# A change to a kernel

A Trainium2 kernel in raw Bass. Each change is traced through the code before it is run; then its result is given, and at the end why.

## The inputs

From the reference program:

~~~python
kernel_name = 'mk_recurrent_d1_jaxref_r8_84aeb4'
_drawn_inputs = setup_inputs
def setup_inputs(seed: int=0):
    np.random.seed(seed)
    _w = jnp.asarray
    def _L0_attn_setup():
        import jax, jax.numpy as jnp
        import numpy as np
        H = 512
        D = 1024
        N = 16
        K = 4
        R = 32
        BATCH = 1
        L = 256
        EPS = 1e-06
        def _rmsnorm(x, w):
            return x * jax.lax.rsqrt(jnp.mean(x * x, axis=-1, keepdims=True) + EPS) * w
        key = jax.random.key(seed)
        ks = jax.random.split(key, 10)
        s = 0.02
        return {'hidden_states': jax.random.normal(ks[0], (BATCH, L, H), jnp.float32), 'W_in': jax.random.normal(ks[1], (2 * D, H), jnp.float32) * s, 'conv_w': jax.random.normal(ks[2], (D, K), jnp.float32) * s, 'conv_b': jax.random.normal(ks[3], (D,), jnp.float32) * s, 'Wx': jax.random.normal(ks[4], (R + 2 * N, D), jnp.float32) * s, 'dt_ln_w': jnp.ones((R,), jnp.float32), 'b_ln_w': jnp.ones((N,), jnp.float32), 'c_ln_w': jnp.ones((N,), jnp.float32), 'Wdt': jax.random.normal(ks[5], (D, R), jnp.float32) * s, 'dt_bias': jax.random.normal(ks[6], (D,), jnp.float32) * s, 'A': -jnp.exp(jax.random.normal(ks[7], (D, N), jnp.float32) * 0.5), 'D_param': jnp.ones((D,), jnp.float32), 'W_out': jax.random.normal(ks[8], (H, D), jnp.float32) * s}
    _L0_attn_in = _L0_attn_setup()
    def _L0_ffn_setup():
        import jax, jax.numpy as jnp
        import numpy as np
        HIDDEN = 512
        INTER = 1376
        key = jax.random.key(seed)
        k0, k1, k2, k3 = jax.random.split(key, 4)
        scale_h = 1.0 / np.sqrt(HIDDEN)
        scale_i = 1.0 / np.sqrt(INTER)
        return {'x': jax.random.normal(k0, (4, 32, HIDDEN), dtype=jnp.float32), 'w_gate': jax.random.normal(k1, (INTER, HIDDEN), dtype=jnp.float32) * scale_h, 'w_up': jax.random.normal(k2, (INTER, HIDDEN), dtype=jnp.float32) * scale_h, 'w_down': jax.random.normal(k3, (HIDDEN, INTER), dtype=jnp.float32) * scale_i}
    _L0_ffn_in = _L0_ffn_setup()
    _d = {'L0_attn_hidden_states': _L0_attn_in['hidden_states'], 'L0_attn_W_in': _L0_attn_in['W_in'], 'L0_attn_conv_w': _L0_attn_in['conv_w'], 'L0_attn_conv_b': _L0_attn_in['conv_b'], 'L0_attn_Wx': _L0_attn_in['Wx'], 'L0_attn_dt_ln_w': _L0_attn_in['dt_ln_w'], 'L0_attn_b_ln_w': _L0_attn_in['b_ln_w'], 'L0_attn_c_ln_w': _L0_attn_in['c_ln_w'], 'L0_attn_Wdt': _L0_attn_in['Wdt'], 'L0_attn_dt_bias': _L0_attn_in['dt_bias'], 'L0_attn_A': _L0_attn_in['A'], 'L0_attn_D_param': _L0_attn_in['D_param'], 'L0_attn_W_out': _L0_attn_in['W_out'], 'L0_ffn_w_gate': _L0_ffn_in['w_gate'], 'L0_ffn_w_up': _L0_ffn_in['w_up'], 'L0_ffn_w_down': _L0_ffn_in['w_down']}
    _x0 = _d['L0_attn_hidden_states']
    _d['L0_attn_hidden_states'] = jax.random.normal(jax.random.fold_in(jax.random.key(seed), 1), (4, 512, 512), dtype=_x0.dtype)
    del _x0
    return _d
def setup_inputs(seed=0):
    import zlib
    import numpy as np
    out = dict(_drawn_inputs(seed))
    spreads = {'L0_attn_dt_ln_w': (1.0, 0.2),
     'L0_attn_b_ln_w': (1.0, 0.2),
     'L0_attn_c_ln_w': (1.0, 0.2),
     'L0_attn_D_param': (1.0, 0.2)}
    factors = {}
    for name, (base, spread) in spreads.items():
        noise = np.random.default_rng([zlib.crc32(name.encode()), seed]).standard_normal(out[name].shape)
        drawn = base * np.exp(spread * noise) if base else spread * noise
        out[name] = jnp.asarray(drawn.astype(out[name].dtype))
    for name, factor in factors.items():
        out[name] = (out[name] * factor).astype(out[name].dtype)
    return out
~~~

## The kernel

This version passes the check below. Parts that the changes do not touch are left out, as marked.

~~~python
import numpy as np
import concourse.bass as bass
from concourse import mybir
from concourse.alu_op_type import AluOpType as ALU
from contextlib import ExitStack
NB, T, H, D, N, R, KC, I = 4, 512, 512, 1024, 16, 32, 4, 1376
P = 128
KH, KD, KI, TC = H // P, D // P, -(-I // P), T // P
HF = 2
JH = KD // HF
UNITS = N * HF
SLOTS = 2 * UNITS
# ... lines 13 to 20 stand in the diff
FFN0, GATE1, OUT0, U0, DOWN0, GATE0 = 0, 11, 13, 17, 21, 27
ENTRIES = 29
TAIL_DOWN, TAIL_OUT = 29, 35
FIRST = [U0, U0 + 1, U0 + 2, U0 + 3, GATE0, GATE0 + 1]
# ... lines 25 to 36 left out
           55: (3, range(0, 3)), 56: (3, range(3, 6)), 57: (3, range(6, 9)), 58: (3, range(9, 11))}
DOWN_BANK, DOWN_SILU = (1, 1, 0, 1), {43: 0, 48: 1, 57: 2, 62: 3}
U_BANK, GATE0_BANK = (2, 0), (2, 0, 1, 2)
# ... lines 40 to 46 stand in the diff
    jobs = [(FFN0 + t, shift(first) + Q_FFN + 2 * t) for t in range(KI)]
    jobs += [(GATE1 + e, shift(first) + Q_GATE1 + 2 * e) for e in range(2)]
    jobs = [(k, q, q + 1) for k, q in jobs]
# ... lines 50 to 60 left out
for first in (True, False):
    OFF[first] = [(u, c) for u in range(UNITS) for c in handed_over(u, first)]
    OFF_ADDS[first] = [(u, c) for u, c in OFF[first] if u % N > 0]
    ON[first] = [(u, c) for u in range(UNITS) for c in range(TC) if (u, c) not in OFF[first]]
def total(acts, b):
    return 0 if isinstance(b, int) and b == 0 else b * len(acts[False]) + len(acts[True]) - len(acts[False])
def done_by(acts, b, u, c):
    return total(acts, b) + len([a for a in acts[isinstance(b, int) and b == 0] if a <= (u, c)])
# ... lines 69 to 73 left out
    before = max(r for r in range(s - SLOTS, s) if dbu_buffer(r % SLOTS) == dbu_buffer(s))
# ... lines 75 to 77 left out
def load_order(first, last):
    acts = [(2 * i + 0.5, "row", i) for i in range(UNITS - (B_RING if last else 0))]
    if not last:
        acts += [(S_Z0 + 3.5, "b_rows", 0)]
# ... lines 82 to 88 left out
        used += [(down_done(d) + 2.7, DOWN0 + d) for d in range(6)]
    acts += [(t, "used", k) for t, k in used]
    jobs = split_order(first)
# ... lines 92 to 98 stand in the diff
        after["row", 25] = "x_last"
    if not first:
        after["used", OUT0] = "xres"
        after["row", 20] = "store"
    return [(what, k, after.get((what, k))) for _, what, k in sorted(acts)]
def build(nc, x, w_ring, w_x, w_dt, conv_w, conv_b, a_par, d_par, ln_w, ident_d, out):
# ... lines 105 to 109 left out
    with ctx:
        def sb(name, shape, dtype=fp32):
            return ctx.enter_context(nc.sbuf_tensor("sb_" + name, shape, dtype))
        def ps(name):
            return ctx.enter_context(nc.psum_tensor(name, [P, T], fp32))
# ... lines 115 to 121 stand in the diff
        dpar = sb("dpar", [P, KD])
        lnw = sb("lnw", [P, F])
        ident = sb("ident", [P, P])
        half = sb("half", [P, 3 * TC])
        per = sb("per", [P, 2, 3 * TC])
        eps = sb("eps", [P, 2, 3 * TC])
        ring = sb("ring", [P, W_RING, 2, H])
        w_sp = sb("w_sp", [P, HI_RING, 2, 2, H], fp32r)
        w_hi, w_lo = w_sp[:, :, 0], w_sp[:, :, 1]
        x_hi = sb("x_hi", [P, KH, T], fp32r)
        x_lo = sb("x_lo", [P, KH, T], fp32r)
        un = sb("un", [P, KD, T])
        u = sb("u", [P, KD, T])
        delta = sb("delta", [P, KD, T])
        v = sb("v", [P, KD, T])
        sgate = sb("sgate", [P, KD, T])
# ... lines 138 to 144 stand in the diff
        yT = sb("yT", [P, TC, D])
        part = sb("part", [P, 2, H])
# ... lines 147 to 153 stand in the diff
        ms = sb("ms", [P, 3, TC, 3])
        pj = [ps(f"pj{i}") for i in range(4)]
        dA = [ps(f"dA{i}") for i in range(2)]
        hT = [ps(f"hT{i}") for i in range(H_BANKS)]
        cth = v[:, 0:2]
        first_ssm_bank = hT + dA
        first_u_bank = [hT[0]] + pj + pj[:3]
        first_z_bank = hT + pj[2:]
        tail_bank = dA + hT
        w_cache = nc.dram_tensor("w_cache", [N_SPLIT, P, 2, 2, H], fp32, kind="Internal").ap()
        b_dram = [nc.dram_tensor(f"b_rows{q}", [N, T], fp32, kind="Internal").ap() for q in range(HF)]
        const_in = sem("const_in")
        id_in = sem("id_in")
        x0_in = [sem(f"x0_in{t}") for t in range(TC)]
        init_done = sem("init_done")
# ... lines 169 to 181 left out
        hi_done = sem("hi_done")
        lo_done = sem("lo_done")
# ... lines 184 to 190 left out
        sq_done = sem("sq_done")
        ms_done = sem("ms_done")
        mse_done = sem("mse_done")
        rms_done = sem("rms_done")
        sw_done = sem("sw_done")
# ... lines 196 to 201 stand in the diff
        z_ps = sem("z_ps")
        za_done = sem("za_done")
        ze_done = sem("ze_done")
# ... lines 205 to 234 left out
        oT_ps = sem("oT_ps")
        o_done = sem("o_done")
        xr_in = sem("xr_in")
# ... lines 238 to 244 stand in the diff
            return isinstance(b, int) and b == NB - 1
        def place(b, k):
            if isinstance(b, int) and b == 0:
                return len(FIRST) + RING_FIRST.index(k)
            before = len(FIRST) + len(RING_FIRST)
# ... lines 250 to 252 left out
        def loaded(b, k):
            value = 16 * (place(b, k) // W_RING + 1)
            return value if isinstance(b, int) and b == 0 else (b - 1) * (16 * len(RING_MID) // W_RING) + value
        def cached(b, o):
            r = o % HI_RING
            if isinstance(b, int) and b == 0:
# ... lines 259 to 261 left out
        def split(k):
            return len(FIRST) + ORDINAL[k] + 1
# ... lines 264 to 267 left out
        def step_there(c, p):
            if p >= 2:
                return del_done, c * 2 + p + 1
            if isinstance(c, int) and c == 0:
# ... lines 272 to 278 left out
        block = ctx.enter_context(nc.Block())
        @block.sync
        def _(sp):
# ... lines 282 to 288 stand in the diff
                sp.dma_start(w_cache[o], w_sp[:, buf].bitcast(fp32)).then_inc(wc_out[buf], 16)
            for t in range(TC):
                sp.dma_start(xio[:, t, :], x[0, t * P:(t + 1) * P, :]).then_inc(x0_in[t], 16)
            for p in range(len(FIRST) + W_RING):
                if p >= W_RING:
                    sp.wait_ge(lo_done, p - W_RING + 1)
# ... lines 295 to 305 stand in the diff
                row(m)
            def sequence(b, first, last):
                def used(k):
                    if last and k >= U0:
                        sp.wait_ge(tail_ps, k - U0 + 1)
                    elif k in ORDINAL:
                        sp.wait_ge(lo_done, split(k))
                        keep(ORDINAL[k], ORDINAL[k] % HI_RING)
                    elif k < U0:
                        sp.wait_ge(op_ps, (b - 1) * KH + k - OUT0 + 1)
                    else:
                        sp.wait_ge(dn_ps, b * 3 * KH + 2 * (k - DOWN0) + 2)
# ... lines 318 to 326 left out
                def from_cache(o):
                    c = b + 1 if o < 2 else b
                    if o < 2:
                        sp.wait_ge(gt_ps, c * KD + 4 - 2 * o)
                    elif o < GATE1 + 2:
                        sp.wait_ge(fu_ps, b * KI + o - 1)
                    elif o < GATE1 + 4:
                        sp.wait_ge(gt_ps, b * KD + JH + 2 * (o - GATE1 - 2) + 2)
                    else:
                        if first:
                            for r in range(HI_RING):
                                sp.wait_ge(wc_out[r], 16 * (2 + len(range(r, min(o - 1, N_MADE), 2))))
                        sp.wait_ge(u_ps, (b + 1) * KD + 2 * (o - GATE1 - 4) + 2)
                    sp.dma_start(w_sp[:, o % HI_RING].bitcast(fp32), w_cache[o]).then_inc(wl_in[o % HI_RING], 16)
                for what, k, after in load_order(first, last):
                    if after == "x_last":
                        sp.wait_ge(out_dma, b * 16)
                    if what == "row":
                        if first and k == 0:
                            sp.wait_ge(dBu_first, 2)
                        else:
                            sp.wait_ge(*pairs_made(b, 2 * k + 2))
                        row(k + B_RING)
                    elif what == "used":
                        used(k)
# ... lines 352 to 362 stand in the diff
                    if after == "store":
                        sp.dma_start(rows(out, b - 1), xio[:, :, :]).then_inc(out_dma, 16)
                    if after == "x_last":
                        sp.dma_start(xio[:, :, :], rows(x, b)).then_inc(xr_in, 16)
            sequences(sequence)
            for c in range(TC):
                sp.wait_ge(o_done, (NB - 1) * TC + c + 1)
                sp.dma_start(out[NB - 1, c * P:(c + 1) * P, :], xio[:, c, :]).then_inc(out_dma, 16)
            sp.wait_ge(out_dma, (NB - 1 + TC) * 16)
        @block.scalar
        def _(act):
            act.dma_start(ident[:, :], ident_d).then_inc(id_in, 16)
# ... lines 375 to 377 left out
            def round_x(c, k, bank):
                act.wait_ge(xT_ps, c * KH + k + 1)
                nc.scalar.copy(x_hi[:, k, :], bank[:, :]).then_inc(xh_done, 1)
            def ln_apply(c, t):
                if t == 0:
                    act.wait_ge(ln_rstd, 2 * c + 2)
                nc.scalar.activation(xio[:, t, :], xio[:, t, :], ACT.Identity, bias=rstd[:, 2, t:t + 1],
                                     scale=rstd[:, 1, t:t + 1]).then_inc(xn_done, 1)
            def round_w(slot, buf):
                nc.scalar.copy(w_hi[:, buf], ring[:, slot]).then_inc(hi_done, 1)
# ... lines 388 to 394 left out
            def round_entry(b, o, k):
# ... lines 396 to 399 left out
                elif o < GATE1 + 2:
                    act.wait_ge(fu_ps, b * KI + o - 1)
                elif o < GATE1 + 4:
# ... lines 403 to 406 left out
            def first_tap(c, j, bank):
                act.wait_ge(u_ps, c * KD + j + 1)
                if not (isinstance(c, int) and c == 0):
                    act.wait_ge(v_done, c * PAIRS)
                    act.wait_ge(ud_done, (c - 1) * KD + j + 1)
                nc.scalar.activation(un[:, j, :], bank[:, :], ACT.Identity, bias=cb[:, j:j + 1],
                                     scale=cw[:, j, KC - 1:KC]).then_inc(tap0_done, 1)
# ... lines 414 to 416 left out
                    act.wait_ge(u_done, c * KD + j - 1)
                nc.scalar.activation(cth[:, j % 2, :], un[:, j, :], ACT.Tanh).then_inc(th_done, 1)
            def conv_plus1(c, j):
# ... lines 420 to 427 stand in the diff
            def apply_rms(c):
# ... lines 429 to 436 stand in the diff
                for t in range(TC):
                    taken = nc.scalar.activation(cs_act[:, t, :], ssm[:, t, R + N:F], ACT.Copy, scale=ms[:, 2, t, 2:3])
                taken.then_inc(csa_done, 1)
                act.wait_ge(csa_done, c + 1)
            def hand_dt(c, bank):
                act.wait_ge(dtT_ps, c + 1)
                if not (isinstance(c, int) and c == 0):
# ... lines 444 to 450 stand in the diff
                nc.scalar.activation(v[:, j, :], bank[:, :], ACT.Abs).then_inc(za_done, 1)
                act.wait_ge(za_done, evacuated(c, j))
                nc.scalar.activation(v[:, j, :], v[:, j, :], ACT.Exp, scale=-1.0).then_inc(ze_done, 1)
            def softplus_direct(c, j, bank):
                act.wait_ge(z_ps, c * KD + j + 1)
                nc.scalar.activation(v[:, j, :], bank[:, :], ACT.Exp).then_inc(ze_done, 1)
# ... lines 457 to 460 left out
            def gate_tanh(c, j, bank):
                act.wait_ge(gt_ps, c * KD + j + 1)
                nc.scalar.activation(sgate[:, j, :], bank[:, :], ACT.Tanh, scale=0.5).then_inc(gtt_done, 1)
# ... lines 464 to 469 left out
            act.wait_ge(const_in, N_CONST)
            act.wait_ge(half_done, 2)
            act.wait_ge(init_done, N_INIT)
            for j in range(KD + 1):
                if j < KD:
                    first_tap(0, j, first_u_bank[j])
                    if j % 2 == 1 and j // 2 + HI_RING < len(FIRST):
                        round_first(j // 2 + HI_RING)
                if j > 0:
# ... lines 479 to 487 stand in the diff
            hand_dt(0, dA[0])
            for p in range(2):
# ... lines 490 to 492 left out
                if p == 1:
                    act.wait_ge(del_done, 1)
                    for e in range(2):
                        nc.scalar.activation(dA[e][:, :], delta[:, e, :], ACT.Exp, scale=apar[:, e, 0:1]).then_inc(dA_done, 1)
                for j in (2 * p, 2 * p + 1):
                    softplus_log(0, j, delta)
            def sequence(b, first, last):
                def decay(s):
                    hf = s // UNITS
                    for e in range(2):
                        g = 2 * s + e
                        n, j = g // JH % N, hf * JH + g % JH
# ... lines 505 to 508 left out
                        nc.scalar.activation(dA[g % 2][:, :], delta[:, j, :], ACT.Exp,
                                             scale=apar[:, j, n:n + 1]).then_inc(dA_done, 1)
                q_ffn, q_gate1, q_xt = [q + shift(first) for q in (Q_FFN, Q_GATE1, Q_XT)]
                def side(s):
# ... lines 513 to 519 left out
                    if s % 2 == 0 and 0 <= t < KI:
# ... lines 521 to 523 left out
                        nc.scalar.activation(S[:, t, :], pj[2 * t % 3][:, :], ACT.Tanh, scale=0.5).then_inc(fth_done, 1)
# ... lines 525 to 544 left out
                    if 0 <= p < PAIRS:
                        if p == 0 and not first:
                            act.wait_ge(op_ps, b * KH)
                        for j in (2 * p, 2 * p + 1):
                            nc.scalar.activation(u[:, j, :], un[:, j, :], ACT.Copy,
                                                 scale=dpar[:, j:j + 1]).then_inc(ud_done, 1)
                    if last:
                        if s in (S_TAIL_DOWN[0] + 9, S_TAIL_DOWN[1] + 9):
# ... lines 553 to 555 left out
                            for c in (2 * m, 2 * m + 1):
                                nc.scalar.activation(gT[:, c, :], pj[c][:, :], ACT.Tanh, scale=0.5).then_inc(gth_done, 1)
# ... lines 558 to 574 left out
                    if s in DOWN_SILU:
# ... lines 576 to 579 left out
                        nc.scalar.activation(gT[:, e, :], pj[DOWN_BANK[e]][:, :], ACT.Tanh, scale=0.5).then_inc(gth_done, 1)
# ... lines 581 to 585 left out
                def take_state(i, c, carried):
# ... lines 587 to 589 left out
                    if n == 0:
                        if not first:
                            act.wait_ge(yb_ps, (b - 1) * KD + (hf + 1) * JH)
                        dst = yT[:, c, hf * JH * P:(hf + 1) * JH * P]
                    else:
# ... lines 595 to 599 left out
                        dst = part[:, (len(acts) - q) % 2, :]
                    nc.scalar.activation(dst, hT[c % H_BANKS][:, :], ACT.Copy, scale=cs_act[:, c, n:n + 1]).then_inc(ev_done, 1)
# ... lines 602 to 617 left out
        def _(pool):
            pool.wait_ge(init_done, N_INIT)
            def power_ln(c):
                pool.wait_ge(ln_stat, (c + 1) * TC)
                nc.gpsimd.tensor_tensor(mv[:, 0, :], stats[:, :, 1], stats[:, :, 4], ALU.add).then_inc(ln_aggr, 1)
                nc.gpsimd.tensor_tensor(mv[:, 1, :], stats[:, :, 1], stats[:, :, 4], ALU.subtract).then_inc(ln_aggr, 1)
# ... lines 624 to 647 left out
            def rest_w(slot, buf, count):
                pool.wait_ge(hi_done, count)
                nc.gpsimd.tensor_tensor(w_lo[:, buf], ring[:, slot], w_hi[:, buf].bitcast(fp32),
                                        ALU.subtract).then_inc(lo_done, 1)
            def conv_silu(c, j):
                pool.wait_ge(th1_done, c * KD + j + 1 if isinstance(c, int) and c == 0 else c * KD + j - 1)
# ... lines 654 to 665 left out
            def add_part(b, i, c, carried):
                acts = OFF_ADDS[isinstance(b, int) and b == 0 and not carried]
                q, hf = acts.index((i, c)), i // N
                done = done_before if carried else done_by
                pool.wait_ge(ev_done, done(OFF, b, i, c))
                before = [a for a in acts[:q] if a[1] == c and a[0] // N == hf]
                if i > 0 and c not in handed_over(i - 1, acts is OFF_ADDS[True]):
                    pool.wait_ge(y_done, done(ON, b, i - 1, c))
                elif before:
# ... lines 675 to 681 left out
            for j in range(KD):
                p = j // 2 + HI_RING
                if j % 2 == 0 and p < len(FIRST):
# ... lines 685 to 690 stand in the diff
            nc.gpsimd.tensor_tensor(ms[:, 2, :, 2:3], ms[:, 1, :, 2:3], half[:, 0:TC].unsqueeze(2), ALU.pow).then_inc(rms_done, 1)
            def sequence(b, first, last):
                for s in range(SLOTS):
                    i, hf = s // 2, s // UNITS
                    j = hf * JH + 2 * (s % 2)
                    if s == UNITS - 12:
                        pool.wait_ge(b_out[1], (b + 1) * 16)
                    if s == SLOTS - 4 and not last:
                        pool.wait_ge(b_out[0], (b + 2) * 16)
                        if not first:
                            pool.wait_ge(out_dma, b * 16)
# ... lines 702 to 711 left out
                    nc.gpsimd.tensor_tensor(dBu[:, dbu_buffer(s), :, :], v[:, j:j + 2, :],
                                            bb[:, i % B_RING, :].unsqueeze(1).to_broadcast([P, 2, T]),
# ... lines 714 to 744 left out
                    if s == S_DTT + 1:
# ... lines 746 to 755 left out
        def _(dve):
            nc.vector.memset(half[:, :], -0.5).then_inc(init_done, 1)
            nc.vector.memset(per[:, 0], 4.0 / H).then_inc(init_done, 1)
            nc.vector.memset(eps[:, 0], 4.0 * LN_EPS).then_inc(init_done, 1)
            nc.vector.memset(eps[:, 1], RMS_EPS).then_inc(init_done, 1)
# ... lines 761 to 767 stand in the diff
                    dve.wait_ge(x0_in[t], 16)
                elif t == 0:
                    dve.wait_ge(x_in, c * 16)
                nc.vector.bn_stats(stats[:, t, :], xio[:, t, :]).then_inc(ln_stat, 1)
            def rest_x(c, k, bank):
                dve.wait_ge(xh_done, c * KH + k + 1)
                nc.vector.tensor_tensor(x_lo[:, k, :], bank[:, :], x_hi[:, k, :].bitcast(fp32),
                                        ALU.subtract).then_inc(xT_done, 1)
            def taps(c, j, bank):
                acc = un[:, j, :]
                for k in range(1, KC):
# ... lines 779 to 782 left out
                    nc.vector.scalar_tensor_tensor(
                        out=acc[:, k:T], in0=bank[:, 0:T - k], scalar=cw[:, j, KC - 1 - k:KC - k],
                        in1=acc[:, k:T], op0=ALU.mult, op1=ALU.add).then_inc(tap_done, 1)
            def weigh(t, p_ssm):
                nc.vector.tensor_tensor(ssm[:, t, :], p_ssm, lnw[:, :].unsqueeze(1).to_broadcast([P, t.stop - t.start, F]),
                                        ALU.mult).then_inc(sw_done, 1)
# ... lines 789 to 796 stand in the diff
            def gate_silu(c, j, bank):
                dve.wait_ge(gtt_done, c * KD + j + 1)
                nc.vector.scalar_tensor_tensor(out=sgate[:, j, :], in0=sgate[:, j, :], scalar=1.0, in1=bank[:, :],
                                               op0=ALU.add, op1=ALU.mult).then_inc(sg_done, 1)
            def add_ud(b, j, bank):
                dve.wait_ge(yb_ps, b * KD + j + 1)
                dve.wait_ge(ud_done, b * KD + j + 1)
                nc.vector.tensor_tensor(u[:, j, :], u[:, j, :], bank[:, :], ALU.add).then_inc(yu_done, 1)
            def scale_g(t, bank):
                nc.vector.scalar_tensor_tensor(out=gT[:, t, :], in0=bank[:, :], scalar=0.25, in1=gT[:, t, :],
                                               op0=ALU.mult, op1=ALU.mult).then_inc(og_done, 1)
            def ffn_silu(b, t, bank):
                dve.wait_ge(gth_done, b * KH + t + 1)
                nc.vector.scalar_tensor_tensor(out=gT[:, t, :], in0=gT[:, t, :], scalar=1.0, in1=bank[:, :],
# ... lines 811 to 815 left out
            nc.vector.tensor_tensor(mv[:, 1, :], stats[:, :, 1], stats[:, :, 4], ALU.subtract).then_inc(ln_aggr, 1)
# ... lines 817 to 826 left out
            dve.wait_ge(const_in, N_CONST)
            nc.vector.tensor_scalar(cw[:, :, :], cw[:, :, :], 0.5, None, ALU.mult).then_inc(half_done, 1)
            nc.vector.tensor_scalar(cb[:, :], cb[:, :], 0.5, None, ALU.mult).then_inc(half_done, 1)
# ... lines 830 to 833 left out
                taps(0, j, first_u_bank[j])
            for j in (KD - 2, KD - 1):
                dve.wait_ge(th_done, j + 1)
# ... lines 837 to 842 stand in the diff
            nc.vector.tensor_scalar(ms[:, 1, :, 1:3], ms[:, 0, :, 1:3], 1.0 / N, RMS_EPS, ALU.mult, ALU.add).then_inc(mse_done, 1)
# ... lines 844 to 849 stand in the diff
                    dve.wait_ge(sp_done, j + 1)
                    step = nc.vector.scalar_tensor_tensor(out=delta[:, j, :], in0=delta[:, j, :], scalar=Z_MAX, in1=first_z_bank[j][:, :],
                                                          op0=ALU.min, op1=ALU.max)
# ... lines 853 to 858 left out
                nc.vector.tensor_tensor(dBu[:, dbu_buffer(p), :, :], v[:, pair, :], bb[:, 0, :].unsqueeze(1).to_broadcast([P, 2, T]),
                                        ALU.mult).then_inc(dBu_first, 1)
            first_pair(0)
            def sequence(b, first, last):
                def add_state(i, c, carried):
                    n, hf = i % N, i // N
# ... lines 865 to 881 left out
                def side(s):
# ... lines 883 to 920 left out
                    if 0 <= c < TC and not first:
# ... lines 922 to 924 left out
                        nc.vector.tensor_tensor(xio[:, c, :], xio[:, c, :], pj[3][:, :], ALU.add).then_inc(o_done, 1)
# ... lines 926 to 937 left out
                    if s == S_SQ:
                        rms_squares(b + 1)
# ... lines 940 to 945 stand in the diff
                        j = Z0_AT.index(s - 4)
                        dve.wait_ge(sp_done, (b + 1) * KD + j + 1)
                        nc.vector.scalar_tensor_tensor(out=delta[:, j, :], in0=v[:, j, :], scalar=Z_MAX, in1=pj[Z0_BANK[j]][:, :],
                                                       op0=ALU.min, op1=ALU.max).then_inc(zd_done, 1)
                for s in range(SLOTS):
# ... lines 951 to 957 left out
                    for e in range(2):
                        g = 2 * s + e
                        dve.wait_ge(dA_done, b * SCANS + g + 1)
                        nc.vector.tensor_tensor_scan(h[:, i % 2, 2 * part + e, :], dA[g % 2][:, :], dBu[:, dbu_buffer(s), e, :],
                                                     0.0, ALU.mult, ALU.add).then_inc(scan_done, 1)
                    for c in (2 * part, 2 * part + 1):
                        if i > 0 and c not in handed_over(i - 1, first):
                            add_state(i - 1, c, False)
                        elif i == 0 and not first and c not in handed_over(UNITS - 1, False):
# ... lines 967 to 982 left out
            for c in range(TC):
# ... lines 984 to 988 left out
                nc.vector.tensor_tensor(xio[:, c, :], gT[:, c, :], xio[:, c, :], ALU.add).then_inc(o_done, 1)
        @block.tensor
        def _(pe):
# ... lines 992 to 997 left out
            def first_from_x(bank):
                hi, lo = w_hi[:, 0, 0], w_lo[:, 0, 0]
                pe.wait_ge(hi_done, 1)
                for kk in range(KH):
                    pe.wait_ge(xh_done, kk + 1)
                    nc.tensor.matmul(bank[:, :], hi[:, kk * P:(kk + 1) * P], x_hi[:, kk, :], start=(kk == 0), stop=False)
                pe.wait_ge(lo_done, 1)
                for kk in range(KH):
                    nc.tensor.matmul(bank[:, :], lo[:, kk * P:(kk + 1) * P], x_hi[:, kk, :], start=False, stop=False)
                for kk in range(KH):
                    pe.wait_ge(xT_done, kk + 1)
                    done = nc.tensor.matmul(bank[:, :], hi[:, kk * P:(kk + 1) * P], x_lo[:, kk, :], start=False, stop=(kk == KH - 1))
                done.then_inc(u_ps, 1)
            def from_x(bank, buf, part, ready, new_x=None):
                hi, lo = w_hi[:, buf, part], w_lo[:, buf, part]
                products = [(w, xs, kk) for w, xs in ((lo, x_hi), (hi, x_lo), (hi, x_hi)) for kk in range(KH)]
                for p, (w, xs, kk) in enumerate(products):
                    if new_x is not None and p <= KH:
                        pe.wait_ge(xT_done if p == KH else xh_done, new_x + (KH if p == KH else p + 1))
                    done = nc.tensor.matmul(bank[:, :], w[:, kk * P:(kk + 1) * P], xs[:, kk, :],
                                            start=(p == 0), stop=(p == len(products) - 1))
                done.then_inc(ready, 1)
            def to_ssm(dst, t, j):
                return nc.tensor.matmul(dst, un[:, j, t * P:(t + 1) * P], wx[:, j, :], start=(j == 0), stop=(j == KD - 1))
            def transpose_dt(c, bank):
# ... lines 1023 to 1034 stand in the diff
            for t in range(TC):
                pe.wait_ge(xn_done, t + 1)
                for kk in range(KH):
                    done = nc.tensor.transpose(pj[kk][:, t * P:(t + 1) * P], xio[:, t, kk * P:(kk + 1) * P], ident[:, :])
# ... lines 1039 to 1041 left out
            for j in range(1, KD):
                if j % 2 == 0:
                    pe.wait_ge(lo_done, j // 2 + 1)
# ... lines 1045 to 1047 left out
            pe.wait_ge(const_in, N_CONST)
            for j in range(KD):
                pe.wait_ge(u_done, j + 1)
                for t in range(TC):
                    if j == 0:
                        pe.wait_ge(tap_done, KC - 1)
                    done = to_ssm(first_ssm_bank[t][:, 0:F], t, j)
            done.then_inc(ssm_ps, 1)
            for j in range(2):
                if j == 0:
                    pe.wait_ge(lo_done, 5)
                pe.wait_ge(tap_done, KD * (KC - 1))
                from_x(pj[j], 0, j, gt_ps)
            pe.wait_ge(sq_done, TC)
# ... lines 1062 to 1064 left out
            for j in range(2, JH):
                if j == 2:
                    pe.wait_ge(lo_done, 6)
# ... lines 1068 to 1070 left out
            def sequence(b, first, last):
                q_ffn, q_gate1, q_xt = [q + shift(first) for q in (Q_FFN, Q_GATE1, Q_XT)]
                def weights(b, k):
                    if k in ORDINAL and ORDINAL[k] < N_MADE and isinstance(b, int) and b == 0:
                        pe.wait_ge(lo_done, split(k))
# ... lines 1076 to 1083 left out
                def misc(s):
# ... lines 1085 to 1125 left out
                    if 0 <= j < JH:
                        if j > 0:
                            pe.wait_ge(yu_done, b * KD + j)
                        else:
                            pe.wait_ge(y_done, done_by(ON, b, N - 1, TC))
                            pe.wait_ge(yp_done, done_by(OFF_ADDS, b, N - 1, TC))
# ... lines 1132 to 1138 left out
                    if s in SSM_AT:
# ... lines 1140 to 1142 left out
                        for t in SSM_AT[s]:
                            for j in range(KD):
                                done = to_ssm(pj[3][:, t * F:(t + 1) * F], t, j)
                        if TC - 1 in SSM_AT[s]:
                            done.then_inc(ssm_ps, 1)
                    if s == S_DTT:
                        pe.wait_ge(sq_done, b + 1 + TC)
# ... lines 1150 to 1156 stand in the diff
                        to_delta(b + 1, j, pj[Z0_BANK[j]])
                def ffn(c, q):
                    t, part = q // 2, q % 2
                    if part == 0:
                        weights(c, FFN0 + t)
                    if q < 3 and isinstance(c, int) and c == 0:
                        pe.wait_ge(*[(sg_done, 3), (sg_done, 4), (del_done, 2)][q])
                    elif q < 2:
                        pe.wait_ge(g_done, (c - 1) * KH + 3 + q)
                    elif q == 2:
                        pe.wait_ge(zd_done, c * JH)
                    elif part == 0:
# ... lines 1169 to 1327 left out
def kernel(**inputs):
    import concourse.bacc as bacc
    from concourse.bass_utils import run_bass_kernel_spmd
    def get(name):
        return np.asarray(inputs[name])
    def tiles(w):
        return np.ascontiguousarray(w.reshape(-1, P, w.shape[1]).transpose(1, 0, 2))
    def pad(w, rows):
        return np.concatenate([w, np.zeros((rows - w.shape[0], w.shape[1]), w.dtype)])
# ... lines 1337 to 1340 left out
    w_in = get("L0_attn_W_in").T
    gate, up = (columns(pad(get(f"L0_ffn_{n}"), KI * P).T) for n in ("w_gate", "w_up"))
    down = pad(get("L0_ffn_w_down").T, -(-KI // 4) * 4 * P)
    w_out = get("L0_attn_W_out").T
    by_h = [np.ascontiguousarray(w.reshape(-1, P, KH, P).transpose(2, 0, 1, 3)) for w in (w_out, down)]
    by_h = [w.reshape(-1, 4, P, P).transpose(0, 2, 1, 3).reshape(-1, P, 4 * P) for w in by_h]
    entries = np.concatenate([
        np.stack([gate, up], 2),
        entry(columns(w_in[:, D + D // 2:])),
        entry(by_h[0]),
        entry(columns(w_in[:, :D])),
        entry(by_h[1]),
        entry(columns(w_in[:, D:D + D // 2])),
        entry(down.reshape(-1, P, H)),
        entry(w_out.reshape(KD, P, H)),
    ])
    arrays = {
# ... lines 1358 to 1364 stand in the diff
        "d_par": get("L0_attn_D_param").reshape(KD, P).T,
        "ln_w": np.concatenate([get("L0_attn_dt_ln_w"), get("L0_attn_b_ln_w"), get("L0_attn_c_ln_w")]),
        "ident": np.eye(P, dtype=np.float32),
# ... lines 1368 to 1370 left out
    for name in arrays:
        arrays[name] = np.ascontiguousarray(arrays[name])
        args.append(nc.dram_tensor(name, arrays[name].shape, mybir.dt.float32, kind="ExternalInput").ap())
    out = nc.dram_tensor("out", (NB, T, H), mybir.dt.float32, kind="ExternalOutput").ap()
# ... lines 1375 to 1377 left out
~~~

## The check

Each version is built for the chip and then run in the instruction-level simulator with its race detector on. The run must end, and the outputs must be finite and agree with the reference within bounds. A version can fail by a data race, a semaphore race, a deadlock, NaN or inf, wrong values, a read of memory that it has not written, or a refusal by the build. The simulator fills memory that was never written with NaN and refuses most reads of bytes that still belong to an earlier tile. The race detector takes semaphore waits and drains, with what follows from them, as order. Queue order serves between TensorE's matmuls and transposes, except in the row-tile case below; on another engine it does not order a compute instruction's write after an earlier compute instruction's read, whatever the distance. It also counts as data races, when nothing orders them, two engines on one PSUM bank and 32-partition quadrant, reads included; two matmuls from different row tiles of one tiling mode into one bank and quadrant; and two Pool instructions in which different Q7 cores both read or both write the same 16 partitions, the cores being counted from each operand's start partition. A wait on an engine's compute instruction covers its earlier compute instructions. Most reads of SBUF or PSUM bytes last written under another tensor's name are refused, padding included.

## Change 1, to the kernel above

~~~diff
--- before.py
+++ after.py
@@ -13,8 +13,8 @@
 SCANS = UNITS * JH
 PAIRS = KD // 2
 F = R + 2 * N
-G = R + 1
-FN = F + 1
+G = 3 * R + 2
+FN = G + N
 LN_EPS, RMS_EPS = 1e-5, 1e-6
 Z_MAX = 44.0
 W_RING, HI_RING, B_RING, U_RING, H_BANKS = 2, 2, 2, 3, 2
@@ -40,7 +40,7 @@
 SSM_AT = {47: (0, 1), 48: (2, 3)}
 S_YB1, S_Z1, S_OT, S_YB0, S_SQ, S_DTT, S_Z0 = 1, 5, 32, 36, 52, 53, 54
 S_TAIL_DOWN, S_TAIL_OUT = (33, 41), 50
-Z0_AT, Z0_BANK = (54, 55, 57, 58), (3, 2, 3, 2)
+Z0_AT, Z0_BANK = (55, 56, 57, 58), (3, 2, 3, 2)
 def shift(first):
     return 0 if first else -LEAD
 def split_order(first):
@@ -92,7 +92,7 @@
     acts += [(jobs[o - 2][2] + 2.7, "cached", o) for o in range(N_MADE if first else 2, N_SPLIT) if not (last and jobs[o][0] >= U0)]
     if not last:
         acts += [(GATE0_AT[1] + 2.7, "cached", 1), (GATE0_AT[3] + 2.7, "cached", 0)]
-    after = {("row", 7): "b_half"}
+    after = {("row", 1): "b_half"}
     if not last:
         after["row", 5] = "x"
     else:
@@ -115,7 +115,7 @@
         def sem(name):
             return ctx.enter_context(nc.semaphore(name))
         wx = sb("wx", [P, KD, F])
-        wdt = sb("wdt", [G, D])
+        wdt = sb("wdt", [G, D], fp32r)
         cw = sb("cw", [P, KD, KC])
         cb = sb("cb", [P, KD])
         apar = sb("apar", [P, KD, N])
@@ -138,7 +138,7 @@
         ssm = sb("ssm", [P, TC, F])
         nrm = sb("nrm", [P, TC, FN])
         cs = sb("cs", [P, TC, N])
-        dtB = sb("dtB", [G + N, T])
+        dtB = sb("dtB", [G, T], fp32r)
         bb = sb("bb", [P, B_RING, T])
         dBu = sb("dBu", [P, U_RING, 2, T])
         h = sb("h", [P, 2, JH, T])
@@ -147,7 +147,9 @@
         cs_act = sb("cs_act", [P, TC, N])
         gT = sb("gT", [P, KH, T])
         xio = sb("xio", [P, TC, H])
+        b_rows = xio[3 * R:FN, 0, :]
         S = sb("S", [P, KI, T])
+        wdt_raw = S[0:G, 0:D // T, :].rearrange("p a t -> p (a t)")
         stats = sb("stats", [P, TC, 6])
         mv = sb("mv", [P, 3, TC])
         rstd = sb("rstd", [P, 3, TC])
@@ -196,6 +198,9 @@
         nrm_done = sem("nrm_done")
         dtT_ps = sem("dtT_ps")
         dtT_done = sem("dtT_done")
+        dtl_done = sem("dtl_done")
+        wh_done = sem("wh_done")
+        wl_done = sem("wl_done")
         cs_done = sem("cs_done")
         b_out = [sem(f"b_out{q}") for q in range(HF)]
         b_in = [sem(f"b_in{r}") for r in range(B_RING)]
@@ -238,7 +243,7 @@
         out_dma = sem("out_dma")
         tail_ps = sem("tail_ps")
         last_ps = sem("last_ps")
-        consts = [(cw, conv_w), (cb, conv_b), (wx, w_x), (wdt, w_dt), (apar, a_par), (dpar, d_par)]
+        consts = [(cw, conv_w), (cb, conv_b), (wx, w_x), (wdt_raw, w_dt), (apar, a_par), (dpar, d_par)]
         N_INIT = 7
         N_CONST = 16 * (len(consts) + 1)
         def last_one(b):
@@ -282,7 +287,7 @@
             def load(slot, source):
                 sp.dma_start(ring[:, slot], w_ring[source]).then_inc(w_in[slot], 16)
             def write_b(q):
-                sp.dma_start(b_dram[q], dtB[G:G + N, :]).then_inc(b_out[q], 16)
+                sp.dma_start(b_dram[q], b_rows[G - 3 * R:, :]).then_inc(b_out[q], 16)
             def row(m):
                 sp.dma_start(bb[:, m % B_RING, :], b_dram[m % UNITS // N][m % N, :].partition_broadcast(P)).then_inc(b_in[m % B_RING], 16)
             def keep(o, buf):
@@ -295,11 +300,11 @@
                 load(p % W_RING, (FIRST + RING_FIRST)[p])
                 if p == 0:
                     for dst, src in consts:
-                        sp.dma_start(dst[:], src).then_inc(const_in, 16)
+                        sp.dma_start(dst if dst is wdt_raw else dst[:], src).then_inc(const_in, 16)
                     sp.dma_start(lnw[:, :], ln_w.partition_broadcast(P)).then_inc(const_in, 16)
                 if p - W_RING >= 2:
                     keep(N_MADE + p - W_RING - 2, p % HI_RING)
-            sp.wait_ge(dtT_done, 1)
+            sp.wait_ge(dtT_done, 2)
             write_b(0)
             sp.wait_ge(b_out[0], 16)
             for m in range(B_RING):
@@ -352,11 +357,12 @@
                     elif what == "cached":
                         from_cache(k)
                     elif what == "b_rows":
-                        sp.wait_ge(dtT_done, b + 2)
+                        sp.wait_ge(dtT_done, 2 * (b + 2))
                         write_b(0)
                     if after == "b_half":
                         write_b(1)
                     if after == "x":
+                        sp.wait_ge(b_out[1], (b + 1) * 16)
                         sp.dma_start(xio[:, :, :], rows(x, b + 1)).then_inc(x_in, 16)
                     if after == "xres":
                         sp.dma_start(xio[:, :, :], rows(x, b - 1)).then_inc(xr_in, 16)
@@ -420,8 +426,7 @@
                 act.wait_ge(th_done, c * KD + j + 1)
                 nc.scalar.activation(cth[:, j % 2, :], cth[:, j % 2, :], ACT.Copy, bias=1.0).then_inc(th1_done, 1)
             def copy_squares(t, p_ssm):
-                nc.scalar.activation(nrm[:, t, 0:R], p_ssm[:, :, 0:R], ACT.Square)
-                nc.scalar.activation(nrm[:, t, G:FN], p_ssm[:, :, R:F], ACT.Square).then_inc(sq_done, 1)
+                nc.scalar.activation(nrm[:, t, 0:F], p_ssm[:, :, 0:F], ACT.Square).then_inc(sq_done, 1)
             def squares(c):
                 act.wait_ge(ssm_ps, c + 1)
                 copy_squares(slice(0, TC), pj[3][:, 0:TC * F].rearrange("p (c f) -> p c f", f=F))
@@ -429,8 +434,9 @@
                 act.wait_ge(rms_done, 1 if isinstance(c, int) and c == 0 else c + 2)
                 act.wait_ge(sw_done, c + TC)
                 for t in range(TC):
-                    nc.scalar.activation(nrm[:, t, 0:R], ssm[:, t, 0:R], ACT.Copy, scale=ms[:, 2, t, 0:1])
-                    scaled = nc.scalar.activation(nrm[:, t, G:G + N], ssm[:, t, R:R + N], ACT.Copy, scale=ms[:, 2, t, 1:2])
+                    nc.scalar.activation(nrm[:, t, 0:3 * R].rearrange("p (q r) -> p q r", r=R),
+                                         ssm[:, t, 0:R].unsqueeze(1).to_broadcast([P, 3, R]), ACT.Copy, scale=ms[:, 2, t, 0:1])
+                    scaled = nc.scalar.activation(nrm[:, t, G:FN], ssm[:, t, R:R + N], ACT.Copy, scale=ms[:, 2, t, 1:2])
                 scaled.then_inc(nrm_done, 1)
             def take_c(c):
                 act.wait_ge(ev_done, total(OFF, c))
@@ -444,7 +450,10 @@
                     act.wait_ge(z_ps, c * KD)
                     for q in range(HF):
                         act.wait_ge(b_out[q], c * 16)
-                nc.scalar.copy(dtB[:, :], bank[0:G + N, :]).then_inc(dtT_done, 1)
+                nc.scalar.copy(dtB[:, :], bank[0:G, :]).then_inc(dtT_done, 1)
+                if not (isinstance(c, int) and c < 2):
+                    act.wait_ge(out_dma, (c - 1) * 16)
+                nc.scalar.copy(b_rows[:, :], bank[3 * R:FN, :]).then_inc(dtT_done, 1)
             def softplus_exp(c, j, bank):
                 act.wait_ge(z_ps, c * KD + j + 1)
                 nc.scalar.activation(delta[:, j, :], bank[:, :], ACT.Relu)
@@ -479,9 +488,12 @@
                     conv_tanh(0, j - 1)
                     if j - 1 < KD - 2:
                         conv_plus1(0, j - 1)
+            nc.scalar.copy(wdt[:, :], wdt_raw).then_inc(wh_done, 1)
             act.wait_ge(ssm_ps, 1)
             for t in range(TC):
                 copy_squares(slice(t, t + 1), first_ssm_bank[t][:, 0:F].unsqueeze(1))
+            act.wait_ge(wl_done, 2)
+            nc.scalar.copy(wdt[3 * R:3 * R + 1, :], wdt_raw[3 * R:3 * R + 1, :]).then_inc(wl_done, 1)
             gate_tanh(0, 0, pj[0])
             apply_rms(0)
             nc.scalar.preload_act_table_set("natural_log_exp_and_others")
@@ -685,6 +697,11 @@
                     rest_w(p % W_RING, p % HI_RING, p + 1)
                 if j < KD - 2:
                     conv_silu(0, j)
+            second = slice(R, 2 * R)
+            pool.wait_ge(wh_done, 1)
+            pool.wait_ge(lo_done, len(FIRST))
+            nc.gpsimd.tensor_tensor(wdt[second, :], wdt_raw[second, :], wdt[second, :].bitcast(fp32), ALU.subtract).then_inc(wl_done, 1)
+            pool.wait_ge(wl_done, 2)
             pool.wait_ge(mse_done, 2)
             nc.gpsimd.tensor_tensor(ms[:, 2, :, 0:2], ms[:, 1, :, 0:2], half[:, 0:2 * TC].rearrange("p (c g) -> p c g", g=2),
                                     ALU.pow).then_inc(rms_done, 1)
@@ -761,7 +778,7 @@
             shares = per[:, 1].rearrange("p (c g) -> p c g", g=3)
             nc.vector.memset(shares[:, :, 0:1], 1.0 / R).then_inc(init_done, 1)
             nc.vector.memset(shares[:, :, 1:3], 1.0 / N).then_inc(init_done, 1)
-            nc.vector.memset(nrm[:, :, R:G], 1.0).then_inc(init_done, 1)
+            nc.vector.memset(nrm[:, :, 3 * R:G], 1.0).then_inc(init_done, 1)
             xT_bank = [pj[2], pj[3], pj[2], pj[3]]
             def ln_stats(c, t):
                 if isinstance(c, int) and c == 0:
@@ -789,8 +806,12 @@
             def rms_squares(c):
                 dve.wait_ge(sq_done, c + TC)
                 nc.vector.tensor_reduce(ms[:, 0, :, 0:1], nrm[:, :, 0:R], AX.X, ALU.add).then_inc(ms_done, 1)
-                nc.vector.tensor_reduce(ms[:, 0, :, 1:3], nrm[:, :, G:FN].rearrange("p c (g n) -> p c g n", n=N),
+                nc.vector.tensor_reduce(ms[:, 0, :, 1:3], nrm[:, :, R:F].rearrange("p c (g n) -> p c g n", n=N),
                                         AX.X, ALU.add).then_inc(ms_done, 1)
+            def rest_dt(c, bank):
+                dve.wait_ge(dtT_done, 2 * c + 1)
+                low = slice(2 * R, 3 * R)
+                nc.vector.tensor_tensor(dtB[low, :], bank[low, :], dtB[low, :].bitcast(fp32), ALU.subtract).then_inc(dtl_done, 1)
             def hand_c(c):
                 dve.wait_ge(csa_done, c + 1)
                 nc.vector.tensor_reduce(cs[:, :, :], cs_act[:, :, :].unsqueeze(3), AX.X, ALU.add).then_inc(cs_done, 1)
@@ -837,6 +858,9 @@
                 dve.wait_ge(u_done, j)
                 nc.vector.scalar_tensor_tensor(out=un[:, j, :], in0=cth[:, j % 2, :], scalar=1.0, in1=un[:, j, :],
                                                op0=ALU.add, op1=ALU.mult).then_inc(u_done, 1)
+            dve.wait_ge(wh_done, 1)
+            ends = slice(3 * R, G)
+            nc.vector.tensor_tensor(wdt[ends, :], wdt_raw[ends, :], wdt[ends, :].bitcast(fp32), ALU.subtract).then_inc(wl_done, 1)
             rms_squares(0)
             dve.wait_ge(ms_done, 2)
             nc.vector.tensor_scalar(ms[:, 1, :, 0:1], ms[:, 0, :, 0:1], 1.0 / R, RMS_EPS, ALU.mult, ALU.add).then_inc(mse_done, 1)
@@ -844,6 +868,7 @@
             for t in range(TC):
                 weigh(slice(t, t + 1), first_ssm_bank[t][:, 0:F].unsqueeze(1))
             gate_silu(0, 0, pj[0])
+            rest_dt(0, dA[0])
             def first_pair(p):
                 pair = slice(2 * p, 2 * p + 2)
                 for j in (2 * p, 2 * p + 1):
@@ -940,6 +965,8 @@
                         weigh(slice(0, TC), pj[3][:, 0:TC * F].rearrange("p (c f) -> p c f", f=F))
                     if s - 4 in GATE0_AT:
                         gate_silu(b + 1, GATE0_AT.index(s - 4), pj[GATE0_BANK[GATE0_AT.index(s - 4)]])
+                    if s == S_DTT + 3:
+                        rest_dt(b + 1, pj[3])
                     if s in DOWN_SILU:
                         ffn_silu(b, DOWN_SILU[s], pj[DOWN_BANK[DOWN_SILU[s]]])
                     if s - 4 in Z0_AT:
@@ -1023,12 +1050,15 @@
                 pe.wait_ge(nrm_done, c + 1)
                 pe.wait_ge(sw_done, c + TC)
                 for t in range(TC):
-                    done = nc.tensor.matmul(bank[0:G + N, t * P:(t + 1) * P], nrm[:, t, 0:G + N], ident[:, :],
+                    done = nc.tensor.matmul(bank[0:FN, t * P:(t + 1) * P], nrm[:, t, :], ident[:, :],
                                             start=True, stop=True)
                 done.then_inc(dtT_ps, 1)
             def to_delta(c, j, bank):
                 if j == 0:
-                    pe.wait_ge(dtT_done, c + 1)
+                    pe.wait_ge(dtT_done, 2 * c + 2)
+                    pe.wait_ge(dtl_done, c + 1)
+                    if isinstance(c, int) and c == 0:
+                        pe.wait_ge(wl_done, 3)
                 nc.tensor.matmul(bank[:, :], wdt[:, j * P:(j + 1) * P], dtB[0:G, :],
                                  start=True, stop=True).then_inc(z_ps, 1)
             pe.wait_ge(id_in, 16)
@@ -1150,7 +1180,9 @@
                         transpose_dt(b + 1, pj[3])
                     if s in Z0_AT:
                         j = Z0_AT.index(s)
-                        if j == 1:
+                        if j == 0:
+                            pe.wait_ge(dtl_done, b + 2)
+                        elif j == 1:
                             pe.wait_ge(sg_done, (b + 1) * KD + JH)
                         elif j > 1:
                             pe.wait_ge(zd_done, b * JH + j - 1)
@@ -1358,7 +1390,7 @@
         "x": get("L0_attn_hidden_states"),
         "w_ring": entries,
         "w_x": tiles(get("L0_attn_Wx").T),
-        "w_dt": np.concatenate([get("L0_attn_Wdt").T, get("L0_attn_dt_bias")[None]]),
+        "w_dt": np.concatenate(3 * [get("L0_attn_Wdt").T] + 2 * [get("L0_attn_dt_bias")[None]]),
         "conv_w": tiles(get("L0_attn_conv_w")),
         "conv_b": get("L0_attn_conv_b").reshape(KD, P).T,
         "a_par": tiles(get("L0_attn_A")),
~~~

### Trace

1. Hunks in order.
 - G becomes 98, FN 114.
 - Z0_AT becomes (55,56,57,58).
 - "b_half" moves from row 7 to row 1.
 - wdt and dtB become [98,·] fp32r.
 - b_rows = xio[96:114,0,:]; wdt_raw = S[0:98,0:2,:] flattened.
 - Semaphores dtl_done, wh_done and wl_done are added, and consts loads wdt_raw.
 - write_b reads b_rows[2:].
 - The SP waits on dtT_done double, and the x load waits on b_out[1].
 - copy_squares is one Square over 0:64; apply_rms writes three dt copies plus B at 98:114.
 - hand_dt makes two copies.
 - The wdt split runs on ACT, Pool and DVE.
 - The ones memset covers 96:98, the reductions are re-indexed, and rest_dt is new.
 - transpose_dt writes 114 rows, and to_delta gains waits.
 - The host stacks w_dt to 98 rows.

2. Values. The stationary rows are raw Wdt three times and bias twice.
 - ACT rounds all 98. Pool turns 32:64 into raw minus rounded. DVE turns 96:98 into residues, then ACT writes row 96 back as rounded bias.
 - wdt is therefore (hi, lo, hi, bias hi, bias lo).
 - dtB starts as rounded (dt, dt, dt, 1, 1), and rest_dt makes 64:96 the residue.
 - The product is hi·hi + lo·hi + hi·lo + bias; only lo·lo is lost, which is tiny.
 - Host rows: 3·32+2 = 98 = G.

3. nrm indices. Squares take columns 0:64; the reductions read 0:32 and 32:64 as two groups of 16, which is the same content as before.
 - apply_rms overwrites 0:96 after `act.wait_ge(rms_done, ...)`, which follows ms_done and mse_done, so the DVE reads are over.
 - Columns 96:98 are never overwritten, and 98:114 are written before nrm_done. The matmul over all 114 columns reads nothing unwritten.
 - The broadcast shape [P,3,32] matches the rearranged output.

4. Can wl_done be met by different increments? Pool and DVE each add 1; ACT adds its 1 only after `act.wait_ge(wl_done, 2)`. Value 2 always means both residues, and value 3 means all.
 - Pool's own `pool.wait_ge(wl_done, 2)` needs DVE, which needs only wh_done and earlier u_done work. ACT issues wh_done right after its tap loop.
 - Pool's lo_done 6 is its own rest_w(5), whose hi_done 6 came from round_first at j=7. No cycle.

5. Pool core mapping. The new instruction starts at partition 32, so cores are counted from there, and neighbours on 128 partitions would clash.
 - Before it stands lo_done ≥ 6. With KD=8 the loop's last Pool instruction is rest_w(5) at j=6 (conv_silu stops at j=5), so that wait covers everything earlier.
 - After it, wl_done ≥ 2 covers itself before the pow. Both sides are fenced.

6. wdt_raw lives in S. The DMA writes it under S's name, and const_in reaches ACT and DVE directly and Pool through wh_done.
 - ACT's later Tanh into S[:,0,:] must follow all reads, and queue order on ACT is not enough. Pool and DVE reads are under wl_done ≥ 2, which ACT awaited.
 - ACT's last read increments wl_done to 3; PE waits 3 in to_delta, and ACT waits z_ps before softplus. That chain ends the concern.

7. hand_dt and rest_dt on one PSUM bank. ACT's first copy reads 0:98 and adds dtT_done 2c+1; DVE then reads quadrant 2 (64:96). ACT's second copy reads 96:114, quadrant 3.
 - The Trainium skill's PSUM page says different quadrants of one bank may be accessed together, so the overlap is no collision.
 - Start partitions 96 and 64 suit their counts, and DVE has one PSUM and one SBUF input, both starting at 64.
 - PE's to_delta j=0 writes pj[3] only after dtT_done 2c+2 and dtl_done c+1. For c=0 ACT overwrites dA[0] after del_done 1, which DVE issues after rest_dt(0), and after z_ps, which follows PE's dtT_done 2.
 - The next dtB write waits z_ps c*KD, covering PE and through it DVE.

8. b_rows inside xio, c=0: x0 is already transposed when hand_dt runs. SP waits dtT_done 2, writes half 0, and waits b_out[0]. At row 1 it writes half 1; at row 5 it waits b_out[1] ≥ 16 before loading x(1).
 - c=1: xio holds a consumed x(1), and no output store has been issued.
 - c=2, in b=1: `act.wait_ge(out_dma, (c - 1) * 16)` gives 16, the store of batch 0. The c=3 case gives 32. All match.
 - The SP "b_rows" wait is 2(b+2), which is c=b+1's second increment.

9. Early write_b(1): does it overwrite b_dram[1] while the previous batch's rows are still being read? Row 1 waits pairs_made(b,4); Pool has then consumed unit 31 of the previous batch, whose row had to have landed.
 - Rows 16 onward wait on pairs_made 30, after Pool's b_out[1] wait at s=20.

10. Last batch: no "x" load exists, so xres is the first DMA over b_rows, and it carries no wait on b_out[1]. It follows used(OUT0). If that sorts after row 10 (time 20.5), SP has waited for pairs 22, which Pool makes after its b_out[1] wait at s=20.
 - In middle batches xres must also follow the transposes of x(b+1), loaded after row 5, which points to a late time. The deciding OUT0 time is left out.

11. Deadlock by the new Z0_AT. DVE handles Z0 at +4: slots 59, 60, 61, 62. PE's j=2 at slot 57 waits for zd j=0 at DVE 59, and j=3 at 58 waits for DVE 60. The gap is now 2; it was 1.
 - Would DVE 58's add_state need a transpose that PE queues after slot 57's misc? Unit i finishes scanning at DVE slot 2i+1 and add_state comes at 2i+2 and 2i+3. If PE transposes unit i in its slots 2i and 2i+1, PE slot s serves DVE slot s+2, and the gap of 2 is met. The PE loop order is left out.
 - dtl_done comes at DVE 56 for PE 55, a gap of 1.

12. Space, all tiles printed. Only nrm grows, by 4·49·4 = 784 bytes.
 - Weights and constants up to eps: 7856. ring, w_sp, x_hi, x_lo: 40960, giving 48816. Five large tiles: 81920, giving 130736.
 - ssm 1024, nrm 1824, cs 256, dtB 2048, bb 4096, dBu 12288, h 16384: 168656. yT, part, cs_act: 189392. gT, xio, S: 228304. Small tiles 336: 228640.
 - 224 KiB is 229376, so at most 736 bytes remain. The earlier 227856 already exceeded 208 KiB, so the full 16 KiB scratch is not held back here.

13. Weighing. No printed line gives a certain fault; ordering, indices, quadrants and core mapping close. The open risks are the PE slot order of step 11, the unseen time of xres, and the thin space margin. The riskiest new access is B in xio, closed by `sp.wait_ge(b_out[1], (b + 1) * 16)` and ACT's out_dma wait. The forecast is a pass, with deadlock as the nearest alternative.

Verdict before the run: it passes the check (chance of passing: 73 in 100).

### Result

The version passed the check. It also gave the right result on a Trainium2 chip.

## Why change 1 passed

A near version failed with a data race:

~~~text
RaceCondition: Serialization hazard (Pool instruction with Q7 core 2 reading SBUF partitions 32-47 then Pool instruction with Q7 core 0 reading SBUF partitions 32-47): the earlier instruction is Pool instruction #18 and engine Pool is only synchronized with Pool instructions through #17 when the current instruction issues; two Q7 cores both reading, or both writing, the same 16 SBUF partitions at the same time can corrupt data and hang the Pool engine (seen on trn2 hardware). Make the Pool engine wait for the earlier instruction's completion before it issues the current one.
Earlier instruction:
[cut]
~~~

From that version to this one:

~~~diff
--- before.py
+++ after.py
@@ -700,5 +700,7 @@
             second = slice(R, 2 * R)
             pool.wait_ge(wh_done, 1)
+            pool.wait_ge(lo_done, len(FIRST))
             nc.gpsimd.tensor_tensor(wdt[second, :], wdt_raw[second, :], wdt[second, :].bitcast(fp32), ALU.subtract).then_inc(wl_done, 1)
+            pool.wait_ge(wl_done, 2)
             pool.wait_ge(mse_done, 2)
             nc.gpsimd.tensor_tensor(ms[:, 2, :, 0:2], ms[:, 1, :, 0:2], half[:, 0:2 * TC].rearrange("p (c g) -> p c g", g=2),
~~~

The fragile place is the new Pool instruction on `wdt[second, :]`, whose operands start at partition 32. Cores count from the operand's start, so core 0 serves partitions 32-47 there, while in an instruction starting at partition 0 those partitions belong to core 2. The check's statement and the message give this rule; two cores reading or writing the same 16 partitions together is a hazard on trn2.

The near version lacks both new waits. Its message, core 2 and then core 0 reading 32-47, fits `rest_w(5)` (start 0) followed by the residue (start 32). The operands are not named, so that pair is likely. `wh_done` is ACT's increment and does not cover Pool's last instruction. `pool.wait_ge(lo_done, len(FIRST))` does: six increments include the one on `rest_w(5)`, the last Pool instruction of the loop, since j=6 gives p=5 and `conv_silu` stops at j=5.

On the other side, `pool.wait_ge(wl_done, 2)` holds the `ALU.pow`, which starts at partition 0. DVE adds one and ACT adds its own only after two, so 2 must include Pool's residue. `mse_done` at 2 is raised by DVE and names no Pool work. A version with only the first wait was not run.

The trace in hindsight. Step 5 decided it. It counted cores from partition 32, found `rest_w(5)` at j=6 as the last earlier Pool instruction, and closed both sides with the lo_done and wl_done waits. Step 4 supplies why wl_done at 2 must include Pool's residue.



Step 10 rested on the time of OUT0, which is left out. Step 11 rested on the PE loop order, also left out, so its conditional gap of 2 was not proved from the printed lines. Step 12 recounts to 228640 bytes against 229376, leaving at most 736. The pass settles these doubts for the simulator: the xres order raised no race, the Z0_AT schedule did not deadlock, and the build accepted the space. The right result on the chip is a separate run.

To carry over. When a change adds a Pool instruction whose operands start at a partition other than 0, check that Pool has a wait for the earlier one's completion, or an explicit drain, between it and any earlier or later Pool instruction in which different cores both read or both write the same 16 partitions.
